# A change to a kernel

A Trainium2 kernel in Tile. Each change is traced through the code before it is run; then its result is given, and at the end why.

## The inputs

The reference program's inputs, by name, type and shape:

~~~text
L0_attn_x: float32 [4, 1024, 256]
L0_attn_w_qkv: float32 [768, 256]
L0_attn_w_proj: float32 [256, 256]
L0_attn_b_proj: float32 [256]
L0_attn_q_gamma: float32 [16]
L0_attn_q_beta: float32 [16]
L0_attn_k_gamma: float32 [16]
L0_attn_k_beta: float32 [16]
L0_ffn_w_gate: int32 [768, 256]
L0_ffn_w_up: int32 [768, 256]
L0_ffn_w_down: int32 [256, 768]
L1_attn_w_qkv: float32 [256, 768]
L1_attn_w_out: float32 [256, 256]
L1_attn_head_scales: float32 [8]
L1_ffn_norm_weight: float32 [256]
L1_ffn_router_weight: float32 [16, 256]
L1_ffn_router_bias: float32 [16]
L1_ffn_fc1_weight: float32 [12, 1024, 256]
L1_ffn_fc1_bias: float32 [12, 1024]
L1_ffn_fc2_weight: float32 [12, 256, 1024]
L1_ffn_fc2_bias: float32 [12, 256]
L1_ffn_constant_vectors: float32 [2, 256]
~~~

## The kernel

This version passes the check below. Parts that the changes do not touch are left out, as marked.

~~~python
from contextlib import ExitStack
import numpy as np
import concourse.bass as bass
import concourse.tile as tile
from concourse import mybir
from concourse._compat import with_exitstack
from concourse.masks import make_identity
F32 = mybir.dt.float32
BF16 = mybir.dt.bfloat16
I32 = mybir.dt.int32
AF = mybir.ActivationFunctionType
ALU = mybir.AluOpType
AX = mybir.AxisListType
PSUM = bass.MemoryType.PSUM
DRAM = bass.MemoryType.DRAM
P = 128
B, S, C = 4, 1024, 256
N = B * S
NT = N // P
TB = S // P
# ... lines 21 to 23 left out
FF1, E, EM, CAP = 1024, 16, 12, 512
ECH = CAP // P
NSLOT = EM * CAP
ROW = C + 4
NEG = -1.0e30
@with_exitstack
def postln_layers_kernel(ctx: ExitStack, tc: tile.TileContext, a: dict, out: bass.AP):
    nc = tc.nc
    const = ctx.enter_context(tc.tile_pool(name="const", bufs=1))
    dram = ctx.enter_context(tc.tile_pool(name="dram", bufs=1, space=DRAM))
    ident = const.tile([P, P], F32, name="ident")
    make_identity(nc, ident)
    mask_w = const.tile([P, 512], BF16, name="mask_w")
    nc.gpsimd.memset(mask_w, 0.0)
    nc.gpsimd.affine_select(
        out=mask_w[:, 384:512],
        in_=mask_w[:, 384:512],
        pattern=[[-1, P]],
        compare_op=ALU.is_ge,
        fill=NEG,
        base=0,
        channel_multiplier=1,
    )
    masked = const.tile([P, 512], BF16, name="masked")
    neg_half = const.tile([P, 1], F32, name="neg_half")
    nc.gpsimd.memset(neg_half, -0.5)
    ident_h = const.tile([P, P], BF16, name="ident_h")
    nc.vector.tensor_copy(ident_h, ident)
    ones_h = const.tile([P, P], BF16, name="ones_h")
# ... lines 53 to 59 stand in the diff
        out=before, in_=before, pattern=[[1, P]], compare_op=ALU.is_gt, fill=0.0, base=0, channel_multiplier=-1
    )
    ones = const.tile([P, P], F32, name="ones")
    nc.gpsimd.memset(ones, 1.0)
    eidx_i = const.tile([P, E], I32, name="eidx_i")
    nc.gpsimd.iota(eidx_i, pattern=[[1, E]], base=-E, channel_multiplier=0)
# ... lines 66 to 72 stand in the diff
    count = const.tile([P, E], F32, name="count")
    nc.gpsimd.memset(count, 0.0)
    spacer = const.tile([P, 1], F32, name="spacer")
    spacer2 = const.tile([P, 1], F32, name="spacer2")
    def transpose_to(dst, src, pool, name, copy):
        n = dst.shape[1]
        pt = pool.tile([P, 512], F32, tag="m", name=name)
        for i in range(n):
            nc.tensor.transpose(pt[:, i * P : (i + 1) * P], src(i), ident)
        copy(dst, pt[:, : n * P].rearrange("p (n q) -> p n q", n=n))
    def inv_std(work, var, n, name, rs=None):
        if rs is None:
            rs = work.tile([P, n], F32, tag="rstd", bufs=4, name=f"rs_{name}")
        nc.gpsimd.tensor_scalar(rs, var, 1e-5, None, ALU.add)
        nc.gpsimd.tensor_tensor(rs, rs, neg_half.to_broadcast([P, n]), ALU.pow)
        return rs
    def normalise(x, mean, rs):
        nc.vector.tensor_scalar(x, x, mean, rs, ALU.subtract, ALU.mult)
    with ExitStack() as main:
# ... lines 92 to 98 left out
        ordered = ExitStack()
        ordered.enter_context(tc.manual_schedule())
        due = []
        now_at = [0]
        def later(n, fn):
            due.append((now_at[0] + n, fn))
# ... lines 105 to 121 left out
        def load_ahead():
            b, j, name = xin_next.pop(0)
            t = fa.tile([P, 2, 256], F32, tag="xin", bufs=2, name=f"xin{name}_{b}_{j}")
            lo = b * S + j * 256
            nc.sync.dma_start(t, a["xT"][:, lo : lo + 256].rearrange("(c p) n -> p c n", p=P))
            xin_here.append(((b, j, name), t))
        def take_xin(b, j, name):
            key, t = xin_here.pop(0)
# ... lines 130 to 133 left out
        w0 = fa.tile([P, 2, 3 * C], F32, name="w0")
# ... lines 135 to 150 left out
        nc.scalar.dma_start(gam.rearrange("p s d -> p (s d)"), a["gamma"].partition_broadcast(P))
        bet = act.tile([P, 2, D0], F32, tag="avs", bufs=2, name="bet")
        nc.scalar.dma_start(bet.rearrange("p s d -> p (s d)"), a["beta"].partition_broadcast(P))
        nc.scalar.activation(spacer, neg_half, AF.Sqrt, scale=-1.0)
        wsum0 = act.tile([P, 2, 16], F32, tag="hT", bufs=1, name="wsum0")
        def centre(pr):
            w4 = w0[:, :, pr * 256 : (pr + 1) * 256].rearrange("p c (h d) -> p c h d", h=16)
            nc.vector.tensor_reduce(wsum0, w4, AX.X, ALU.add)
            nc.vector.tensor_scalar_mul(wsum0, wsum0, -1.0 / D0)
            nc.vector.tensor_tensor(w4, w4, wsum0.unsqueeze(3).to_broadcast([P, 2, 16, D0]), ALU.add)
# ... lines 161 to 165 left out
        for s in range(2):
            k = float(D0) ** -0.5 if s == 0 else 1.0
            c_, s_, b_ = [fa.tile([P, TB, D0], F32, name=f"rope_{n}_{s}") for n in ("gc", "gs", "bt")]
            x_ = fa.tile([P, TB, D0], F32, tag="tmpz", bufs=1, name=f"rope_x_{s}")
            for dst, vec, m in ((c_, gam, k * D0**0.5), (b_, bet, k)):
                nc.vector.tensor_tensor(dst, cosT, vec[:, s : s + 1, :].to_broadcast([P, TB, D0]), ALU.mult)
                nc.vector.tensor_scalar_mul(dst, dst, m)
            for dst, vec, m in ((s_, gam, k * D0**0.5), (x_, bet, k)):
                for to, of in swaps:
                    nc.vector.tensor_tensor(
                        dst[:, :, to], sinT[:, :, to], vec[:, s : s + 1, of].to_broadcast([P, TB, half]), ALU.mult
                    )
                nc.vector.tensor_scalar_mul(dst, dst, m)
            nc.vector.tensor_tensor(b_, b_, x_, ALU.add)
            gc.append(c_)
            gs.append(s_)
            bt.append(b_)
        tokq = []
        for i in range(2):
            tok = fa.tile([P, TB, 4, 32], F32, name=f"tokq_{i}")
            nc.gpsimd.memset(tok, 0.0)
            tokq.append(tok)
# ... lines 188 to 195 left out
        def project_qk(pr):
# ... lines 197 to 201 left out
            def roots(lo, hi):
                r = flat[:, lo:hi]
# ... lines 204 to 206 left out
            def piece(j, big):
# ... lines 208 to 219 left out
                nc.scalar.copy(xr[:, 2 * j : 2 * j + 2].rearrange("p t s h d -> p (t s h d)"), ps)
                def sums():
                    nc.vector.tensor_reduce(
                        flat[:, j * 32 : (j + 1) * 32], sq.rearrange("p (h d) -> p h d", d=D0), AX.X, ALU.add
# ... lines 224 to 233 left out
        def project_v(b):
            def piece(j, big):
# ... lines 236 to 248 left out
                nc.scalar.copy(va0[:, 2 * j : 2 * j + 2, :, 0:D0], ps.rearrange("p (t h d) -> p t h d", t=2, h=H0))
            return [lambda big, j=j: piece(j, big) for j in range(4)]
        qk_d, ss_d, v_d = {}, {}, {}
        for b in range(1, B):
            v_d[b] = dram.tile([P, TB * C], F32, name=f"v_d{b}")
# ... lines 254 to 261 left out
        def stash_qk(b, pr):
            kept = {}
            def piece(j, i, big):
# ... lines 265 to 272 left out
                nc.scalar.copy(x[:, i * 256 : (i + 1) * 256], ps[:, 0:256])
                if i == 0:
                    return
                def squares():
                    sq = act.tile([P, 512], F32, tag="q1", bufs=G1, name=f"sqs_{b}_{pr}_{j}")
                    nc.gpsimd.tensor_tensor(sq, x, x, ALU.mult)
                    ss = kept["ss"][:, j * 32 : (j + 1) * 32]
                    later(1, lambda: nc.vector.tensor_reduce(ss, sq.rearrange("p (h d) -> p h d", d=D0), AX.X, ALU.add))
# ... lines 281 to 287 left out
        def stash_v(b):
            kept = {}
            def piece(j, i, big):
# ... lines 291 to 296 left out
                nc.scalar.copy(x[:, i * 256 : (i + 1) * 256], ps[:, 0:256])
# ... lines 298 to 300 left out
        def load_heads(b, pr):
# ... lines 302 to 307 left out
            def roots(k):
                if k == 0:
                    nc.gpsimd.tensor_scalar(flat, flat, D0 * 1e-6, None, ALU.add)
# ... lines 311 to 314 left out
        def load_v(b):
            def piece(j):
                x = fa.tile([P, 2, 256], F32, tag="xin", bufs=2, name=f"vl_{b}_{j}")
                nc.sync.dma_start(x.rearrange("p c n -> p (c n)"), v_d[b][:, j * 512 : (j + 1) * 512])
                to = va0[:, 2 * j : 2 * j + 2, :, 0:D0]
                later(2, lambda: nc.scalar.copy(to, x.rearrange("p t (h d) -> p t h d", h=H0)))
            return [lambda j=j: piece(j) for j in range(4)]
        class Maxima:
            def __init__(self, b, g, engines=None):
# ... lines 324 to 329 left out
                def rotate(s, u):
                    eng, to_tok = engines[s, u], (self.tok, tokk)[s]
                    ts = slice(4 * u, 4 * u + 4)
                    x = xr[:, ts, s, hs, :]
                    if eng is nc.gpsimd:
# ... lines 335 to 337 left out
                    pool, tag = (fa, "tmpz") if eng is nc.gpsimd else (act, "sg")
                    z = pool.tile([P, 4, 4, D0], F32, tag=tag, bufs=1, name=f"z0_{b}_{g}_{s}_{u}")
                    if (s, u) == (0, 0):
                        eng.memset(self.tok[:, :, :, 16:17], 0.0)
                    for to, of in swaps:
                        eng.tensor_tensor(z[:, :, :, to], x[:, :, :, of], over_heads(gs[s][:, :, to], ts), ALU.mult)
                        yield
                    eng.tensor_tensor(y, x, over_heads(gc[s], ts), ALU.mult)
                    yield
                    eng.tensor_tensor(y, y, z, ALU.add)
                    yield
                    eng.tensor_tensor(y, y, ss[:, ts, s, hs].unsqueeze(3).to_broadcast([P, 4, 4, D0]), ALU.mult)
                    yield
                    eng.tensor_tensor(to_tok[:, ts, :, 0:D0], y, over_heads(bt[s], ts), ALU.add)
# ... lines 352 to 364 left out
            def turn(self, s, u, big=False, name=""):
# ... lines 366 to 371 left out
                nc.scalar.copy((self.kT if s else self.qT)[:, u * 512 : (u + 1) * 512], pt)
# ... lines 373 to 382 left out
            def close(self, u):
                ts = slice(4 * u, 4 * u + 4)
                nc.vector.tensor_tensor(
                    self.tok[:, ts, :, 16], self.part[:, ts, 0, :], self.part[:, ts, 1, :], ALU.min
                )
        class Attend:
# ... lines 389 to 404 left out
            def values(self, i):
# ... lines 406 to 416 left out
                if kt == TB - 1:
                    self.avs[qb] = act.tile([P, 512], F32, tag="avs", bufs=2, name=f"avs0_{self.b}_{self.g}_{qb}")
                    nc.scalar.copy(self.avs[qb], self.av)
            def unload(self, qb, big=False):
# ... lines 421 to 426 left out
                nc.vector.tensor_tensor(
# ... lines 428 to 432 left out
                    ALU.mult,
                )
        xs = {}
        def load_x(b, t):
            x = act.tile([P, C], F32, tag="x", bufs=2 * TB, name=f"x_{b}_{t}")
            nc.sync.dma_start(x, a["x"][(b * TB + t) * P : (b * TB + t + 1) * P, :])
            xs[b, t] = x
            later(4, lambda x=x: nc.gpsimd.tensor_tensor(x, x, b0p, ALU.add))
# ... lines 441 to 443 left out
        def add_residual(b, t, ps, name):
            if t % 2 == 0:
                mvs[b] = act.tile([P, 2, 2], F32, tag="mv", bufs=4, name=f"mv_{name}_{b}_{t}")
            x, mv = xs[b, t], mvs[b]
            nc.vector.tensor_tensor(x, ps, x, ALU.add)
            st = act.tile([P, 6], F32, tag="bnst", bufs=4, name=f"st_{name}_{b}_{t}")
            nc.vector.bn_stats(st, x)
            nc.vector.bn_aggr(mv[:, t % 2], st)
            if t % 2:
                key = (b, t // 2)
                def root():
                    rs = inv_std(act, mv[:, :, 1], 2, f"{name}_{b}_{t}")
                    if name == "a1":
# ... lines 457 to 459 left out
                        nc.gpsimd.tensor_tensor(rr, rs, rs, ALU.mult)
                        nc.gpsimd.tensor_tensor(rr, rr, mv[:, :, 1], ALU.mult)
                        inv_std(act, rr, 2, f"rms_{b}_{t}", rr)
                    def rows():
                        for i in range(2):
                            normalise(xs[b, t - 1 + i], mv[:, i, 0:1], rs[:, i : i + 1])
                        open_rows.discard(key)
                    later(1, rows)
                open_rows.add(key)
# ... lines 469 to 478 left out
        def out_project0(b):
            oTs = {}
            def turn(h, c, big):
                if c == 0:
                    oTs[h] = act.tile([P, 2, 512], F32, tag="hT", bufs=1, name=f"oTa0_{b}_{h}")
# ... lines 484 to 488 left out
                nc.scalar.copy(oTs[h][:, c, :], pt)
# ... lines 490 to 504 left out
        def turn_x(b, j, name, big):
# ... lines 506 to 512 left out
            nc.scalar.copy(d.rearrange("p c n -> p (c n)"), pt)
            return d
        def ffn0(b):
            xT, hT = {}, {}
            def turn(j, big):
                xT[j] = turn_x(b, j, "f", big)
            def gate_up(j, f, big):
                if f == 0:
                    hT[j] = act.tile([P, FF0 // P, 256], F32, tag="hT", bufs=1, name=f"hT_{b}_{j}")
                ps = bank(f"gu_{b}_{j}_{f}", big)
                for i, w in enumerate((wg, wu)):
# ... lines 524 to 532 left out
                nc.scalar.activation(sg, ps[:, 0:256], AF.Tanh, scale=0.5)
                nc.vector.scalar_tensor_tensor(sg, sg, 1.0, ps[:, 0:256], ALU.add, ALU.mult)
                nc.vector.tensor_tensor(hT[j][:, f, :], ps[:, 256:512], sg, ALU.mult)
            def down(j, i, big):
                dn = bank(f"dn_{b}_{j}_{i}", big)
                for f in range(FF0 // P):
                    nc.tensor.matmul(
                        dn[:, :C],
                        hT[j][:, f, i * P : (i + 1) * P],
# ... lines 542 to 545 left out
                add_residual(b, 2 * j + i, dn[:, :C], "f")
            out = [lambda big: turn(0, big)]
            for j in range(4):
                out += [lambda big, j=j, f=f: gate_up(j, f, big) for f in range(FF0 // P)]
                if j < 3:
                    out.append(lambda big, j=j: turn(j + 1, big))
# ... lines 552 to 554 left out
        def late_tile(b, shape, dt, tag, bufs, name):
            if b < B - 2:
                return act.tile(shape, dt, tag=tag, bufs=1, name=name)
            return tail.tile(shape, dt, tag=tag, bufs=bufs, name=name)
        def route(b):
# ... lines 560 to 562 left out
            def logits(j, big):
# ... lines 564 to 575 left out
                routed.add((b, j))
                for i in range(2):
                    t = 2 * j + i
                    nc.vector.scalar_tensor_tensor(
                        lgs[b][:, t, :], pl[:, i * E : (i + 1) * E], rrs[b][:, t : t + 1], rb, ALU.mult, ALU.add
                    )
            tu, lo = [[lambda big, j=j, f=f: f(j, big) for j in range(4)] for f in (turn, logits)]
            return tu, lo
        def dispatch(b, big, part=None):
            n = TB if part is None else TB // 2
            first = 0 if part is None else part * n
            name = f"{b}" if part is None else f"{b}{'ab'[part]}"
            v = {}
            def small(key, w=n, dt=F32):
                v[key] = act.tile([P, w], dt, tag=f"v_{key}", bufs=1, name=f"{key}_{name}")
                return v[key]
            def over_e(t):
                return t.unsqueeze(2).to_broadcast([P, n, E])
            def logits():
                return lgs[b][:, first : first + n, :]
            eidx_b = eidx.unsqueeze(1).to_broadcast([P, n, E])
            rows = slice(b * TB + first, b * TB + first + n)
            def choose(k):
# ... lines 599 to 605 stand in the diff
                        v[key] = act.tile([P, 2, n], F32, tag=f"v_{key}", bufs=1, name=f"{key}_{name}")
                g, i, o = v["g"][:, k], v["ei"][:, k], v["oh", k]
                nc.vector.tensor_reduce(g, lg, AX.X, ALU.max)
                nc.vector.tensor_tensor(o, lg, over_e(g), ALU.is_equal)
                nc.vector.tensor_tensor(o, o, eidx_b, ALU.mult)
                nc.vector.tensor_reduce(i, o, AX.X, ALU.min)
                nc.vector.tensor_tensor(o, eidx_b, over_e(i), ALU.is_equal)
                if k == 0:
                    nc.vector.scalar_tensor_tensor(lg, o, NEG, lg, ALU.mult, ALU.add)
                else:
                    nc.vector.tensor_tensor(v["w"][:, 1], g, v["g"][:, 0], ALU.subtract)
                    nc.vector.memset(v["w"][:, 0], 1.0)
                    nc.scalar.activation(v["w"][:, 1], v["w"][:, 1], AF.Exp)
            def queue():
                both, cum = v["both"], v["cum"]
                nc.vector.tensor_tensor(both, v["oh", 0], v["oh", 1], ALU.add)
                nc.vector.tensor_copy(cum[:, 0], count)
                for t in range(n):
                    nc.vector.tensor_tensor(cum[:, t + 1] if t + 1 < n else count, cum[:, t], both[:, t], ALU.add)
            def prepare():
                ei, none = v["ei"], none_f[:, :, rows]
                nc.vector.tensor_scalar(v["step"], ei, -float(EM), None, ALU.is_ge)
                nc.vector.tensor_scalar(v["at"], ei, float(CAP), float(NSLOT), ALU.mult, ALU.add)
                nc.vector.tensor_tensor(v["at"], v["at"], none, ALU.subtract)
                v["meta"] = meta = act.tile([P, n, 4], F32, tag="v_meta", bufs=1, name=f"meta_{name}")
                nc.vector.tensor_copy(meta[:, :, 0], ei[:, 0])
                nc.vector.tensor_copy(meta[:, :, 3].bitcast(I32), tok_i[:, rows])
            def positions():
                v["pos"] = pos = bank(f"pos_{name}", big)[:, : n * E]
                nc.tensor.matmul(pos, before, v["both"].rearrange("p t e -> p (t e)"), start=True, stop=False)
                nc.tensor.matmul(pos, ones, v["cum"].rearrange("p t e -> p (t e)"), start=False, stop=True)
            def places():
                nc.vector.tensor_copy(v["both"].rearrange("p t e -> p (t e)"), v["pos"])
            def slots():
                pk, keep, w = v["pk"], v["keep"], v["w"]
                none = none_f[:, :, rows]
                for k, scr in enumerate((logits(), v["cum"])):
                    nc.vector.tensor_tensor(scr, v["both"], v["oh", k], ALU.mult)
                    nc.vector.tensor_reduce(pk[:, k], scr, AX.X, ALU.add)
                nc.vector.tensor_scalar(keep, pk, float(CAP), None, ALU.is_lt)
                nc.vector.tensor_tensor(w, w, keep, ALU.mult)
                nc.vector.tensor_tensor(keep, keep, v["step"], ALU.mult)
                nc.vector.tensor_tensor(pk, pk, v["at"], ALU.add)
                nc.vector.tensor_tensor(pk, pk, keep, ALU.mult)
                v["si"] = si = act.tile([P, 2, n], I32, tag="v_si", bufs=2, name=f"si_{name}")
                nc.vector.tensor_tensor(si, pk, none, ALU.add)
            def weights():
                gs, gz, w, meta = small("gs"), small("gz"), v["w"], v["meta"]
                nc.vector.tensor_tensor(gs, w[:, 0], w[:, 1], ALU.add)
                nc.vector.tensor_scalar(gz, gs, 0.0, None, ALU.is_le)
                nc.vector.tensor_tensor(gs, gs, gz, ALU.add)
                nc.vector.reciprocal(gs, gs)
                nc.vector.tensor_tensor(w, w, gs.unsqueeze(1).to_broadcast([P, 2, n]), ALU.mult)
                nc.vector.tensor_tensor(meta[:, :, 1], w[:, 0], w[:, 1], ALU.subtract)
                nc.vector.tensor_copy(meta[:, :, 2], w[:, 1])
            def shares():
                v["we"] = we = act.tile([P, n, 3], F32, tag="v_we", bufs=3, name=f"we_{name}")
                wo = v["oh", 1][:, :, 1:4]
                for k, t in enumerate((we, wo)):
                    nc.vector.tensor_tensor(
                        t, v["oh", k][:, :, 1:4], v["w"][:, k].unsqueeze(2).to_broadcast([P, n, 3]), ALU.mult
                    )
                nc.vector.tensor_tensor(we, we, wo, ALU.add)
                if b < B - 2:
                    v["cv"] = fa.tile([P, 2, C], F32, tag="xin", bufs=2, name=f"cv_{name}")
                else:
                    v["cv"] = cvs
                    return
# ... lines 674 to 680 stand in the diff
                nc.vector.scalar_tensor_tensor(
                    staged(t // 2)[:, t % 2, 0:C], xs[b, u], rrs[b][:, u : u + 1], nw, ALU.mult, ALU.mult
                )
            def ends(i):
                nc.vector.tensor_copy(staged(i)[:, :, C:ROW], v["meta"][:, 2 * i : 2 * i + 2, :])
            def send(t):
                for k in range(2):
                    nc.gpsimd.memset(spacer, 0.0)
                    ins = nc.gpsimd.indirect_dma_start(
                        out=disp_d,
                        out_offset=bass.IndirectOffsetOnAxis(ap=v["si"][:, k, t : t + 1], axis=0),
                        in_=v["st", t // 2][:, t % 2, :],
                        in_offset=None,
                    )
                    for other in sent:
                        tc.declare_no_dep(ins.ins, other, reason="different rows")
                    sent.append(ins.ins)
            def base(t, k):
                x, u = xs[b, first + t], first + t
                vec = v["cv"][:, k - 1] if k else v["st", t // 2][:, t % 2, 0:C]
                nc.vector.scalar_tensor_tensor(x, vec, v["we"][:, t, k : k + 1], x, ALU.mult, ALU.add)
                if k == 2:
                    based.append(nc.sync.dma_start(acc_rows[:, b * TB + u, :], x).ins)
# ... lines 704 to 708 left out
            bases = [[lambda t=t, k=k: base(t, k) for k in range(3)] for t in range(n)]
# ... lines 710 to 712 left out
            if b < B - 2:
                out += [at_once(queue, prepare), at_once(positions, places), slots, at_once(weights, shares)]
                for t in range(n):
                    out.append(rows_[t] if t % 2 else at_once(ends_[t // 2], rows_[t]))
# ... lines 717 to 720 left out
        sent, based = [], []
        must = mybir.DependencyInfo(mybir.DependencyClass.Sync, mybir.DependencyReason.DATA)
        def load_rows(e, dm):
            n = ECH if e else 1
            for c in range(0, ECH, n):
                lo = e * CAP + c * P
                ins = nc.sync.dma_start(
                    dm[:, c : c + n], disp_d[lo : lo + n * P, :].rearrange("(c p) d -> p c d", p=P)
                )
                for other in sent:
                    tc.add_manual_dep(ins.ins, other.name, must, reason="rows of all tokens")
        qTs, kTs, va1 = {}, {}, {}
        def project1(b):
            xT = {}
            def turn(j, big):
                if j == 0:
# ... lines 737 to 739 left out
                    va1[b] = act.tile([P, TB, C], F32, tag="va1", bufs=1, name=f"va1_{b}")
                xT[j] = turn_x(b, j, "a", big)
            def piece(j, s, big):
# ... lines 743 to 750 left out
                if s == 2:
                    nc.scalar.copy(va1[b][:, 2 * j : 2 * j + 2, :].rearrange("p t c -> p (t c)"), ps)
                else:
                    for g in range(G1):
                        to = (qTs, kTs)[s][b, g][:, j * 256 : (j + 1) * 256]
                        nc.scalar.copy(to, ps[:, g * 256 : (g + 1) * 256])
            out = []
            for j in range(4):
                out.append(lambda big, j=j: turn(j, big))
# ... lines 760 to 762 left out
        class Maxima1:
# ... lines 764 to 767 left out
            def unit(self, t, u):
# ... lines 769 to 781 left out
                for h in range(4):
                    part = self.part[:, t, u, h : h + 1]
                    if diag:
                        nc.vector.tensor_tensor_reduce(
                            masked[:, :n], scs[h][:, :n], mask_w[:, 512 - n :], -1.0, -NEG, ALU.add, ALU.min, part
# ... lines 787 to 789 left out
            def split(self, u):
# ... lines 791 to 794 left out
                for k in range(3):
                    nc.vector.tensor_copy(nm3[:, :, :, k], m)
                    if k < 2:
                        nc.vector.tensor_tensor(m, m, nm3[:, :, :, k], ALU.subtract)
# ... lines 799 to 805 left out
        class Attend1:
            def __init__(self, m, oT):
                self.m, self.oT, self.b, self.g, self.pes = m, oT, m.b, m.g, {}
            def scores(self, i):
# ... lines 810 to 825 left out
                for hp in range(2):
# ... lines 827 to 829 left out
                    if kt >= 4 * qb:
                        d = pe[:, :, off : off + P]
                        nc.gpsimd.affine_select(
                            out=d,
                            in_=d,
                            pattern=[[0, 2], [1, P]],
                            compare_op=ALU.is_ge,
                            fill=0.0,
                            base=0,
                            channel_multiplier=-1,
                        )
                    pes.append(pe)
                self.pes[i] = pes
            def values(self, i):
# ... lines 844 to 850 left out
                for k, av in enumerate(self.av):
# ... lines 852 to 860 left out
                if kt == 4 * qb + 3:
# ... lines 862 to 865 left out
                    nc.scalar.copy(rc, self.av[1])
                    nc.scalar.copy(vs, self.av[0])
                    def divide(k):
                        q = slice(k * P, (k + 1) * P)
                        nc.vector.reciprocal(rc[:, q], rc[:, q])
                        to = self.oT[:, self.g, qb * 512 + k * P : qb * 512 + (k + 1) * P]
                        nc.gpsimd.tensor_tensor(to, vs[:, q], rc[:, q], ALU.mult)
# ... lines 873 to 876 left out
        def first_units(b):
            oq0[b] = act.tile([P, TB, C], F32, tag="oq", bufs=2, name=f"oq0_{b}")
            last = None
            for g in range(G0):
# ... lines 881 to 883 left out
                for i in range(16):
                    for hp in range(2):
# ... lines 886 to 893 left out
                        if hp == 0:
                            if i > 0:
                                at.values(i - 1)
                            elif last is not None:
                                last.values(15)
                            if i == 3:
                                groups[n].turn(0, 1, name="a")
                            if i == 5 and last is not None:
                                last.unload(1)
# ... lines 903 to 908 left out
                    if i == 0:
                        groups[n].close(1)
# ... lines 911 to 915 left out
                    if i == 8 and mx is not None:
                        mx.close(0)
                    yield
                last = at
            last.values(15)
            def end(big):
                last.unload(1, big)
            ends[b] = end
        def second_units(b):
# ... lines 925 to 932 left out
            last, to_turn = None, []
            for n in many:
                sc = scores.pop(0) if len(ahead) < 19 else None
                turns, to_turn = to_turn, []
                todo = [ahead.pop(0) for _ in range(n)]
                def maxima():
                    h, g, k = todo.pop(0)
                    mx[g].unit(*halves[h][k])
                    if k == len(halves[h]) - 1:
                        mx[g].split(h)
                        to_turn.append((g, h))
# ... lines 944 to 948 left out
                if last is not None:
                    at[last[0]].values(last[1])
                last = sc
# ... lines 952 to 957 left out
            at[last[0]].values(last[1])
        def weave(units, n, pieces, big, mid=(), at=0, side=(), side_at=0, rate=1):
            mid, side = list(mid), list(side)
            done, total = 0, len(pieces) + len(mid)
            for u, _ in enumerate(units):
                tick()
                for _ in range(rate if u >= side_at else 0):
                    if side:
                        side.pop(0)()
                if u >= at and mid:
                    mid.pop(0)(big)
                    done += 1
                    continue
                left = len(pieces)
                while left and (done < total * (u + 1) // n):
                    pieces.pop(0)(big)
                    done, left = done + 1, left - 1
# ... lines 975 to 980 left out
        def straight(pieces):
            for k, piece in enumerate(pieces):
# ... lines 983 to 985 left out
        first = project_qk(0)
        straight(first[:2])
# ... lines 988 to 991 left out
        straight(first[2:])
# ... lines 993 to 1000 left out
        b0p = wp.tile([P, C], F32, name="b0p")
        nc.sync.dma_start(b0p, a["b0p"].partition_broadcast(P))
        w0p = wp.tile([P, 2, C], F32, name="w0p")
        nc.sync.dma_start(w0p, a["w0p"].rearrange("(c p) f -> p c f", p=P))
        def dequant(src, name, n, scale):
            w = wp.tile([P, n, 2 * FF0 // n], F32, name=name)
            parts = []
            def load():
                wi = act.tile([P, n, 2 * FF0 // n], I32, tag="hT", bufs=1, name=f"{name}_i")
                nc.sync.dma_start(wi, a[src].rearrange("(c p) f -> p c f", p=P))
                parts.append(wi.rearrange("p c f -> p (c f)"))
            def convert(k):
# ... lines 1013 to 1015 left out
                later(1, lambda: nc.vector.tensor_scalar_mul(wf, wf, scale))
# ... lines 1017 to 1020 left out
        w1k = wp.tile([P, 2, C], F32, name="w1k")
        nc.sync.dma_start(w1k, a["w1k"].rearrange("(c p) f -> p c f", p=P))
        w1v = wp.tile([P, 2, C], F32, name="w1v")
        nc.sync.dma_start(w1v, a["w1v"].rearrange("(c p) f -> p c f", p=P))
        w1o = wp.tile([P, 2, C], F32, name="w1o")
        nc.sync.dma_start(w1o, a["w1o"].rearrange("(c p) f -> p c f", p=P))
        dirs = wp.tile([P, H1, 3], F32, name="dirs")
        nc.sync.dma_start(dirs.rearrange("p h d -> p (h d)"), a["dirs"].partition_broadcast(P))
        hsc = wp.tile([P, H1], F32, name="hsc")
        nc.sync.dma_start(hsc, a["hs"].partition_broadcast(P))
# ... lines 1031 to 1033 left out
        def geometric(c):
            if c == 0:
                nc.vector.tensor_tensor(dhs, dirs, hsc.unsqueeze(2).to_broadcast([P, H1, 3]), ALU.mult)
            nc.vector.tensor_tensor(wdir, w1q[:, c, :, 0:3], dirs, ALU.mult)
            nc.vector.tensor_reduce(wsum, wdir, AX.X, ALU.add)
            nc.vector.tensor_tensor(wdir, dhs, wsum.unsqueeze(2).to_broadcast([P, H1, 3]), ALU.mult)
            nc.vector.tensor_scalar_mul(w1q[:, c], w1q[:, c], float(D1) ** -0.5)
            nc.vector.tensor_tensor(w1q[:, c, :, 0:3], w1q[:, c, :, 0:3], wdir, ALU.add)
# ... lines 1042 to 1044 left out
        nc.sync.dma_start(rb, a["rb"].partition_broadcast(P))
        nwc = wp.tile([P, 2], F32, name="nwc")
        nc.sync.dma_start(nwc, a["nwc"])
        nw = wp.tile([P, C], F32, name="nw")
        nc.sync.dma_start(nw, a["nw"].partition_broadcast(P))
        def router():
            nc.vector.tensor_tensor(wr, wr, nwc.unsqueeze(2).to_broadcast([P, 2, E]), ALU.mult)
        empty = {}
        def empty_slots(e):
            if e < 0:
                empty["z"] = z = act.tile([P, ECH, ROW], F32, tag="hT", bufs=1, name="empty")
                nc.gpsimd.memset(z, 0.0)
                none = act.tile([P, ECH], I32, tag="v_none", bufs=1, name="none")
                nc.gpsimd.iota(none, pattern=[[P, ECH]], base=N, channel_multiplier=1)
                nc.gpsimd.tensor_copy(z[:, :, ROW - 1].bitcast(I32), none)
            elif e < EM:
                to = disp_d[e * CAP : (e + 1) * CAP, :].rearrange("(c p) d -> p c d", p=P)
                nc.scalar.dma_start(to, empty["z"])
            else:
                rest = acc_d[N : N + CAP, :].rearrange("(c p) d -> p c d", p=P)
                based.append(nc.sync.dma_start(rest, empty["z"][:, :, 0:C]).ins)
# ... lines 1066 to 1070 left out
        for k, i in enumerate((0, 2, 4, 6, 1, 3, 5, 7, *range(8, 16))):
# ... lines 1072 to 1079 left out
            if k == 8:
                groups[0].close(0)
# ... lines 1082 to 1086 left out
            if 8 <= k < 12:
                second.pop(0)(True)
            else:
                early.pop(0)(False)
        prep = [lambda t=t: load_x(0, t) for t in range(TB)] + [lambda: geometric(0), lambda: geometric(1), router]
        prep += [lambda: empty_slots(-1)] + [lambda: None] * 3 + [lambda e=e: empty_slots(e) for e in range(EM + 1)]
# ... lines 1093 to 1101 left out
        def second_end(b):
            tu, lo = route(b)
            out = [wait] * 3 + out_project1(b) + [wait, tu[0], wait]
            return out + [lo[0], tu[1], wait, lo[1], tu[2], wait, lo[2], tu[3], wait, lo[3]]
        cut = 19
# ... lines 1107 to 1134 left out
        only_first.close()
        mw = ctx.enter_context(tc.tile_pool(name="mw", bufs=1, side="right"))
        tail = ctx.enter_context(tc.tile_pool(name="tail", bufs=1, side="right"))
        def load_expert(e, engine):
            f1 = mw.tile([P, 2, FF1], F32, tag="f1", bufs=2, name=f"f1_{e}")
            nc.sync.dma_start(f1, a["fc1"][e].rearrange("(c p) f -> p c f", p=P))
            f2 = mw.tile([P, FF1 // P, C], F32, tag="f2", bufs=2, name=f"f2_{e}")
            engine.dma_start(f2, a["fc2"][e].rearrange("(c p) f -> p c f", p=P))
            return f1, f2
        loaded = [load_expert(e, nc.sync) for e in range(2)]
        cvs = tail.tile([P, 2, C], F32, name="cvs")
        nc.sync.dma_start(cvs.rearrange("p k c -> p (k c)"), a["cv"].partition_broadcast(P))
        b1 = mw.tile([P, EM, FF1 // P], F32, name="b1")
        nc.sync.dma_start(b1.rearrange("p e f -> p (e f)"), a["b1"])
        b2 = mw.tile([P, EM, C], F32, name="b2")
        nc.sync.dma_start(b2.rearrange("p e c -> p (e c)"), a["b2"].partition_broadcast(P))
        weave(second_units(2), 29, first_end(3) + ffn0(3), True)
        out2, (tu2, lo2) = out_project1(2), route(2)
        proj, out3, (tu, lo) = project1(3), out_project1(3), route(3)
# ... lines 1154 to 1179 left out
        for u, step in enumerate(sends2):
            plan[18 + u].append(step)
        for u, step in enumerate(sums2[1:]):
            plan[20 + u // 3].append(step)
        for u, p in ((16, out3[0]), (17, out3[1]), (19, tu[0]), (20, lo[0]), (20, tu[1]), (21, lo[1])):
            plan[u].append(lambda p=p: p(True))
# ... lines 1186 to 1192 left out
        for u, _ in enumerate(second_units(3)):
            tick()
            for fn in plan[u]:
                fn()
        for _ in range(3):
            tick()
        out3[2](True)
        tick()
        out3[3](True)
        tick()
        tu[2](True)
        tick()
        lo[2](True)
        tu[3](True)
        lo[3](True)
        assert not due
        steps, rows, ends_, sends, sums = dispatch(3, True, 1)
        for step in sends3[1:] + steps[:5] + rows[:1] + steps[5:] + ends_ + rows[1:] + sends:
            step()
        nc.scalar.activation(spacer2, ones[:, 0:1], AF.Gelu)
        dm0 = tail.tile([P, ECH, ROW], F32, name="dm0")
# ... lines 1214 to 1235 stand in the diff
            transpose_to(
                dmT[:, c, :].rearrange("p (n q) -> p n q", n=ECH),
# ... lines 1238 to 1245 stand in the diff
                for c in range(2):
                    nc.tensor.matmul(
                        ph[:, i * CAP : (i + 1) * CAP],
                        f1[:, c, (f + i) * P : (f + i + 1) * P],
                        dmT[:, c, :],
                        start=c == 0,
                        stop=c == 1,
                    )
            for i in range(2):
# ... lines 1255 to 1319 stand in the diff
    half = D0 // 2
    inv_freq = f(1.0) / np.power(f(10000.0), np.arange(half, dtype=f) / f(half))
    ang = np.outer(np.arange(S, dtype=f), inv_freq).astype(f)
    cos, sin = np.cos(ang).astype(f), np.sin(ang).astype(f)
    dirs = np.array([[(h >> 2 & 1) * 2 - 1, (h >> 1 & 1) * 2 - 1, (h & 1) * 2 - 1] for h in range(H1)], f)
    dirs = (dirs / np.sqrt(f(3.0))).astype(f)
    w1 = np.asarray(i["L1_attn_w_qkv"])
    w0 = np.asarray(i["L0_attn_w_qkv"]).T
    w0 = np.concatenate([w0[:, k : k + C // 2] for k in (0, C, C // 2, C + C // 2)] + [w0[:, 2 * C :]], 1)
    arrays = {
        "x": x,
        "xT": x.T,
        "w0qkv": w0,
        "w0p": np.asarray(i["L0_attn_w_proj"]).T,
        "b0p": np.asarray(i["L0_attn_b_proj"]),
        "gamma": np.concatenate([np.asarray(i["L0_attn_q_gamma"]), np.asarray(i["L0_attn_k_gamma"])]),
        "beta": np.concatenate([np.asarray(i["L0_attn_q_beta"]), np.asarray(i["L0_attn_k_beta"])]),
        "cos": np.concatenate([cos, cos], 1),
# ... lines 1338 to 1341 left out
        "w1q": w1[:, :C],
        "w1k": w1[:, C : 2 * C],
        "w1v": w1[:, 2 * C :],
# ... lines 1345 to 1352 left out
        "b1": np.asarray(i["L1_ffn_fc1_bias"]).reshape(EM, FF1 // P, P).transpose(2, 0, 1).reshape(P, -1),
# ... lines 1354 to 1358 left out
def kernel(**inputs):
# ... lines 1360 to 1367 left out
    out = nc.dram_tensor("out_0", (N, C), F32, kind="ExternalOutput").ap()
# ... lines 1369 to 1371 left out
    return r.results[0]["out_0"].reshape(B, S, C)
~~~

## The check

Each version is built for the chip and then run in the instruction-level simulator with its race detector on. The run must end, and the outputs must be finite and agree with the reference within bounds. A version can fail by a data race, a semaphore race, a deadlock, NaN or inf, wrong values, a read of memory that it has not written, or a refusal by the build. The simulator fills memory that was never written with NaN and refuses most reads of bytes that still belong to an earlier tile. Tile gives a tile its slot at its first write; tiles of one tag take their slots in the order in which the code first writes them, while other ready work may be reordered; a deadlock over slots is found when the kernel is built. The race detector takes semaphore waits and drains, with what follows from them, as order. Queue order serves between TensorE's matmuls and transposes, except in the row-tile case below; on another engine it does not order a compute instruction's write after an earlier compute instruction's read, whatever the distance. It also counts as data races, when nothing orders them, two engines on one PSUM bank and 32-partition quadrant, reads included; two matmuls from different row tiles of one tiling mode into one bank and quadrant; and two Pool instructions in which different Q7 cores both read or both write the same 16 partitions, the cores being counted from each operand's start partition. A wait on an engine's compute instruction covers its earlier compute instructions. Most reads of SBUF or PSUM bytes last written under another tensor's name are refused, padding included.

## Change 1, to the kernel above

~~~diff
--- before.py
+++ after.py
@@ -53,7 +53,7 @@
     nc.gpsimd.memset(ones_h, 1.0)
     disp_d = dram.tile([NSLOT + 2 * N, ROW], F32, name="disp_d")
     acc_d = dram.tile([N + CAP, C], F32, name="acc_d")
-    acc_rows = acc_d[0:N, :].rearrange("(p t) d -> p t d", t=NT)
+    acc_rows = acc_d[0:N, :].rearrange("(t p) d -> p t d", p=P)
     before = const.tile([P, P], F32, name="before")
     nc.gpsimd.memset(before, 1.0)
     nc.gpsimd.affine_select(
@@ -66,7 +66,7 @@
     eidx = const.tile([P, E], F32, name="eidx")
     nc.vector.tensor_copy(eidx, eidx_i)
     tok_i = const.tile([P, NT], I32, name="tok_i")
-    nc.gpsimd.iota(tok_i, pattern=[[1, NT]], base=0, channel_multiplier=NT)
+    nc.gpsimd.iota(tok_i, pattern=[[P, NT]], base=0, channel_multiplier=1)
     none_f = const.tile([P, 2, NT], F32, name="none_f")
     for k in range(2):
         nc.vector.tensor_scalar_add(none_f[:, k], tok_i, float(NSLOT + k * N))
@@ -599,7 +599,7 @@
                 assert (b, (first + n) // 2 - 1) in routed
                 lg = logits()
                 if k == 0:
-                    t = late_tile(b, [P, 2, ROW], F32, "xn", 12, f"oh_{name}").rearrange("p i d -> p (i d)")
+                    t = late_tile(b, [P, 2, ROW], F32, "xn", 10, f"oh_{name}").rearrange("p i d -> p (i d)")
                     for i, key in enumerate((("oh", 0), ("oh", 1), "both", "cum")):
                         v[key] = t[:, i * n * E : (i + 1) * n * E].rearrange("p (t e) -> p t e", t=n)
                     for key in ("g", "ei", "pk", "keep", "w", "step", "at"):
@@ -674,7 +674,7 @@
                 nc.sync.dma_start(v["cv"].rearrange("p k c -> p (k c)"), a["cv"].partition_broadcast(P))
             def staged(i):
                 if ("st", i) not in v:
-                    v["st", i] = late_tile(b, [P, 2, ROW], F32, "xn", 12, f"row_{name}_{i}")
+                    v["st", i] = late_tile(b, [P, 2, ROW], F32, "xn", 10, f"row_{name}_{i}")
                 return v["st", i]
             def row(t):
                 u = first + t
@@ -1214,22 +1214,67 @@
         load_rows(0, dm0)
         for step in sums3[1:] + sums:
             step()
-        ordered.close()
     ps_big = ctx.enter_context(tc.tile_pool(name="ps_ph", bufs=2, space=PSUM))
     ps_av = ctx.enter_context(tc.tile_pool(name="ps_py", bufs=2, space=PSUM))
     ps_m = ctx.enter_context(tc.tile_pool(name="ps_pt", bufs=2, space=PSUM))
     mo = ctx.enter_context(tc.tile_pool(name="mo", bufs=1))
+    GRP = 4
+    stored, normed = [], []
+    def load_result(t0):
+        x = mo.tile([P, GRP, C], F32, tag="xo", bufs=NT // GRP, name=f"xo_{t0}")
+        ins = nc.sync.dma_start(x, acc_rows[:, t0 : t0 + GRP, :])
+        for other in added[EM - 2]:
+            tc.add_manual_dep(ins.ins, other.name, must, reason="the experts' rows")
+        return x
+    def moments(x, mv, name):
+        st = mo.tile([P, 6], F32, tag="bnst", bufs=4, name=f"st_o_{name}")
+        nc.vector.bn_stats(st, x)
+        nc.vector.bn_aggr(mv, st)
+    def statistics(x, t0):
+        mv = mo.tile([P, GRP, 2], F32, tag="mvo", bufs=4, name=f"mvo_{t0}")
+        for t in range(GRP):
+            moments(x[:, t], mv[:, t], t0 + t)
+        rs = inv_std(mo, mv[:, :, 1], GRP, f"o_{t0}")
+        sh = mo.tile([P, GRP], F32, tag="sho", bufs=4, name=f"sho_{t0}")
+        nc.gpsimd.tensor_scalar(sh, mv[:, :, 0], -1.0, None, ALU.mult)
+        nc.gpsimd.tensor_tensor(sh, sh, rs, ALU.mult)
+        normed.append((x, mv, rs, sh, t0))
+    def finish():
+        x, mv, rs, sh, t0 = normed.pop(0)
+        for t in range(GRP):
+            if t == GRP - 1:
+                normalise(x[:, t], mv[:, t, 0:1], rs[:, t : t + 1])
+            else:
+                nc.scalar.activation(x[:, t], x[:, t], AF.Identity, bias=sh[:, t : t + 1], scale=rs[:, t : t + 1])
+        to = out[t0 * P : (t0 + GRP) * P, :].rearrange("(t p) d -> p t d", p=P)
+        stored.append(nc.sync.dma_start(to, x).ins)
+    def fill_empty(e, dm):
+        one = mo.tile([P, ROW], F32, tag="one", bufs=1, name=f"one_{e}")
+        ins = nc.sync.dma_start(one, disp_d[e * CAP, :].partition_broadcast(P))
+        for other in sent:
+            tc.add_manual_dep(ins.ins, other.name, must, reason="rows of all tokens")
+        to, gap, away = [mo.tile([P, ECH], F32, tag=n, bufs=1, name=f"{n}_{e}") for n in ("to", "gap", "away")]
+        first = mo.tile([P, 1], F32, tag="first", bufs=1, name=f"first_{e}")
+        to_i = mo.tile([P, ECH], I32, tag="to_i", bufs=2, name=f"to_i_{e}")
+        nc.vector.tensor_copy(first, one[:, C + 3 : C + 4].bitcast(I32))
+        nc.vector.tensor_scalar(first, first, float(N - 1), None, ALU.min)
+        nc.vector.tensor_copy(to, dm[:, :, C + 3].bitcast(I32))
+        nc.vector.tensor_scalar(gap, to, float(N), None, ALU.is_ge)
+        for c in range(ECH):
+            nc.vector.scalar_tensor_tensor(
+                dm[:, c, : C + 3], one[:, : C + 3], gap[:, c : c + 1], dm[:, c, : C + 3], ALU.mult, ALU.add
+            )
+        nc.vector.tensor_scalar(away, to, first, -1.0, ALU.subtract, ALU.mult)
+        nc.vector.tensor_tensor(away, away, gap, ALU.mult)
+        nc.vector.tensor_tensor(to_i, to, away, ALU.add)
+        return to_i
     added = [[]]
-    rows = [dm0]
-    for e in range(EM):
-        f1, f2 = loaded[e]
+    rows, dmTs, ws = {0: dm0}, {}, {}
+    def turn_rows(e):
         dm = rows[e]
-        dmT = mo.tile([P, 2, CAP], F32, tag="dmT", bufs=2, name=f"dmT_{e}")
-        hT = mo.tile([P, FF1 // P, CAP], F32, tag="hTm", bufs=2, name=f"hTm_{e}")
-        if e + 1 < EM:
-            rows.append(mo.tile([P, ECH, ROW], F32, tag="dm", bufs=2, name=f"dm_{e + 1}"))
-            load_rows(e + 1, rows[-1])
-        w = mo.tile([P, ECH], F32, tag="w", bufs=2, name=f"w_{e}")
+        pool, tag = (mo, dict(tag="dmT", bufs=2)) if e else (tail, {})
+        dmTs[e] = dmT = pool.tile([P, 2, CAP], F32, name=f"dmT_{e}", **tag)
+        ws[e] = w = mo.tile([P, ECH], F32, tag="w", bufs=2, name=f"w_{e}")
         nc.vector.scalar_tensor_tensor(w, dm[:, :, C], float(e - EM), dm[:, :, C + 1], ALU.is_equal, ALU.mult)
         nc.vector.tensor_tensor(w, w, dm[:, :, C + 2], ALU.add)
         for c in range(2):
@@ -1238,8 +1283,41 @@
                 lambda i: dm[:, i, c * P : (c + 1) * P],
                 ps_m,
                 f"ptd_{e}_{c}",
-                nc.any.tensor_copy if e else nc.scalar.copy,
+                nc.scalar.copy,
             )
+    placed = []
+    def place(e, c):
+        nc.gpsimd.memset(spacer, 0.0)
+        ins = nc.gpsimd.indirect_dma_start(
+            out=out,
+            out_offset=bass.IndirectOffsetOnAxis(ap=to_is[e][:, c : c + 1], axis=0),
+            in_=xls[e][:, c, :],
+            in_offset=None,
+        )
+        for other in stored + placed[-1:]:
+            tc.add_manual_dep(ins.ins, other.name, must, reason="the rows' last form")
+        placed.append(ins.ins)
+    to_is, xls = {}, {}
+    turn_rows(0)
+    for e in range(EM):
+        last = e == EM - 1
+        near = e >= EM - 2
+        f1, f2 = loaded[e]
+        dm, dmT = rows[e], dmTs[e]
+        hT = mo.tile([P, FF1 // P, CAP], F32, tag="hTm", bufs=2, name=f"hTm_{e}")
+        if near:
+            xls[e] = mo.tile([P, ECH, C], F32, tag="xl", bufs=2, name=f"xl_{e}")
+            for c in range(ECH):
+                ins = nc.gpsimd.indirect_dma_start(
+                    out=xls[e][:, c, :],
+                    out_offset=None,
+                    in_=acc_d,
+                    in_offset=bass.IndirectOffsetOnAxis(ap=to_is[e][:, c : c + 1], axis=0),
+                )
+                for other in added[e]:
+                    tc.add_manual_dep(ins.ins, other.name, must, reason="the same rows")
+        if near and not last:
+            xo = [load_result(t0) for t0 in range(0, NT, GRP)]
         for f in range(0, FF1 // P, 2):
             ph = ps_big.tile([P, S], F32, tag="big", name=f"ph_{e}_{f}")
             for i in range(2):
@@ -1255,65 +1333,60 @@
                 nc.scalar.activation(
                     hT[:, f + i, :], ph[:, i * CAP : (i + 1) * CAP], AF.Gelu, bias=b1[:, e, f + i : f + i + 1]
                 )
+            if f == 0 and not last:
+                if 0 < e:
+                    loaded.append(load_expert(e + 1, nc.scalar))
+                rows[e + 1] = mo.tile([P, ECH, ROW], F32, tag="dm", bufs=2, name=f"dm_{e + 1}")
+                load_rows(e + 1, rows[e + 1])
+        if e >= EM - 3 and not last:
+            to_is[e + 1] = fill_empty(e + 1, rows[e + 1])
+        if near and not last:
+            for k, x in enumerate(xo):
+                statistics(x, k * GRP)
+                if k:
+                    finish()
+            finish()
         yo = mo.tile([P, ECH, C], F32, tag="yo", bufs=2, name=f"yo_{e}")
         added.append([])
         for c in range(ECH):
+            if c == ECH - 1 and not last:
+                turn_rows(e + 1)
             py = ps_av.tile([P, 512], F32, tag="av", name=f"py_{e}_{c}")
             for f in range(FF1 // P):
                 nc.tensor.matmul(py[:, :C], hT[:, f, c * P : (c + 1) * P], f2[:, f, :], start=f == 0, stop=f == FF1 // P - 1)
+            w = ws[e][:, c : c + 1]
             nc.vector.tensor_tensor(yo[:, c, :], py[:, :C], b2[:, e, :], ALU.add)
-            nc.vector.tensor_scalar_mul(yo[:, c, :], yo[:, c, :], w[:, c : c + 1])
-            ins = nc.gpsimd.indirect_dma_start(
-                out=acc_d,
-                out_offset=bass.IndirectOffsetOnAxis(ap=dm[:, c, C + 3 : C + 4].bitcast(I32), axis=0),
-                in_=yo[:, c, :],
-                in_offset=None,
-                compute_op=ALU.add,
-            )
-            for other in added[e + 1]:
-                tc.declare_no_dep(ins.ins, other, reason="different rows")
-            for other in added[e] if e else based:
-                tc.add_manual_dep(ins.ins, other.name, must, reason="the same rows")
-            added[e + 1].append(ins.ins)
-        if e + 2 < EM:
-            loaded.append(load_expert(e + 2, nc.scalar))
-    GRP = 4
-    xo = []
-    for t0 in range(0, NT, GRP):
-        x = mo.tile([P, GRP, C], F32, tag="xo", bufs=NT // GRP, name=f"xo_{t0}")
-        ins = nc.sync.dma_start(x, acc_rows[:, t0 : t0 + GRP, :])
-        for other in added[EM]:
-            tc.add_manual_dep(ins.ins, other.name, must, reason="all experts' rows")
-        xo.append(x)
-    done = []
-    def finish(x, mv, rs, sh, t0):
-        last = t0 + GRP == NT
-        for t in range(GRP):
-            if t == GRP - 1 or (last and t % 2):
-                normalise(x[:, t], mv[:, t, 0:1], rs[:, t : t + 1])
-            else:
-                nc.scalar.activation(x[:, t], x[:, t], AF.Identity, bias=sh[:, t : t + 1], scale=rs[:, t : t + 1])
-            if t % 2 and last:
-                lo = t0 + t - 1
-                eng = nc.sync if t == 1 else nc.scalar
-                eng.dma_start(out[lo * P : (lo + 2) * P, :].rearrange("(t p) d -> p t d", p=P), x[:, t - 1 : t + 1])
-        if not last:
-            nc.sync.dma_start(out[t0 * P : (t0 + GRP) * P, :].rearrange("(t p) d -> p t d", p=P), x)
-    for k, x in enumerate(xo):
-        t0 = k * GRP
-        mv = mo.tile([P, GRP, 2], F32, tag="mvo", bufs=4, name=f"mvo_{t0}")
-        for t in range(GRP):
-            st = mo.tile([P, 6], F32, tag="bnst", bufs=4, name=f"st_o_{t0 + t}")
-            nc.vector.bn_stats(st, x[:, t])
-            nc.vector.bn_aggr(mv[:, t], st)
-        rs = inv_std(mo, mv[:, :, 1], GRP, f"o_{t0}")
-        sh = mo.tile([P, GRP], F32, tag="sho", bufs=4, name=f"sho_{t0}")
-        nc.gpsimd.tensor_scalar(sh, mv[:, :, 0], -1.0, None, ALU.mult)
-        nc.gpsimd.tensor_tensor(sh, sh, rs, ALU.mult)
-        done.append((x, mv, rs, sh, t0))
-        if len(done) > 1:
-            finish(*done.pop(0))
-    finish(*done.pop())
+            if not last:
+                nc.vector.tensor_scalar_mul(yo[:, c, :], yo[:, c, :], w)
+                nc.gpsimd.memset(spacer, 0.0)
+                ins = nc.gpsimd.indirect_dma_start(
+                    out=acc_d,
+                    out_offset=bass.IndirectOffsetOnAxis(ap=dm[:, c, C + 3 : C + 4].bitcast(I32), axis=0),
+                    in_=yo[:, c, :],
+                    in_offset=None,
+                    compute_op=ALU.add,
+                )
+                for other in added[e + 1]:
+                    tc.declare_no_dep(ins.ins, other, reason="different rows")
+                for other in added[e] if e else based:
+                    tc.add_manual_dep(ins.ins, other.name, must, reason="the same rows")
+                added[e + 1].append(ins.ins)
+            if near:
+                x = xls[e][:, c, :]
+                if last:
+                    nc.vector.scalar_tensor_tensor(x, yo[:, c, :], w, x, ALU.mult, ALU.add)
+                else:
+                    nc.vector.tensor_tensor(x, yo[:, c, :], x, ALU.add)
+                mv = mo.tile([P, 2], F32, tag="mvl", bufs=2, name=f"mvl_{e}_{c}")
+                moments(x, mv, f"{e}_{c}")
+                rs = inv_std(mo, mv[:, 1:2], 1, f"l_{e}_{c}")
+                normalise(x, mv[:, 0:1], rs)
+                if last:
+                    place(e, c)
+        if near and not last:
+            for c in range(ECH):
+                place(e, c)
+    ordered.close()
 def _arrays(i):
     f = np.float32
     x = np.asarray(i["L0_attn_x"]).reshape(N, C)
~~~

### Trace

1. Hunks in order.
 - `acc_rows` goes from `(p t)` to `(t p)`. It is a DRAM view of `acc_d`.
 - `tok_i` iota becomes `t*128 + p`.
 - Tag `xn` in pool `tail` drops from 12 to 10 slots, at two call sites.
 - `ordered.close()` moves to the end, so manual order now covers the expert loop.
 - New helpers: `load_result`, `moments`, `statistics`, `fill_empty`, `turn_rows`, `place`; `finish` is rewritten. New tiles in `mo`: `one`, `to`, `gap`, `away`, `first`, `to_i`, `xl`, `mvl`. `dmT_0` goes to `tail`.
 - The last two experts gather rows of `acc_d`, finish them on chip and scatter them to `out`.
 - The weight and `dm` loads move to `f == 0`; the old result loop goes.

2. Token numbering. `load_x` reads rows `(b*TB+t)*P + p`. `base` writes `acc_rows[:, b*TB+u, :]`, now row `(b*TB+u)*128+p`. `tok_i[:, rows]` holds the same number, and `meta[..., 3]` carries it. `load_result` reads `acc_rows[:, t0:t0+4]`, and the store uses `(t p)` over the same rows. `none_f` values remain distinct, 6144 to 14335, inside `NSLOT + 2*N` = 14336. All four agree, and token numbers are now rows of `out`.

3. `xn` with 10 slots. A part dispatch has n=4: one `oh` tile plus two staged rows, 3 tiles. A full one has 1+4=5. Batches 2 and 3 together make 11 or 12 tiles, so one or two slots are reused, by `dispatch(3, True, 1)`. Could that first write wait on a later read? The oldest tiles are batch 2's `oh`, last read in `shares`, and possibly its first staged row, last read by its send and by `base(t, 0)`. The printed `plan[18 + u]` and `plan[20 + u // 3]` run inside `second_units(3)`, before `dispatch(3, True, 1)` is called. Some plan lines are left out, but the printed part gives no backward wait.

4. Space. `tail`: two slots of 2·260·4 = 2080 B go (4160), `dmT_0` adds 2·512·4 = 4096. The net is −64 B, so the peak beside `act` does not rise. `mo` gains `xl` 2·4096 and `one` 1040 plus small tiles, about 9.4 KiB. `mo` comes to about 100 KB (`hTm` 32768, `xo` 32768, `dmT` 8192, `dm` 8320, `yo` 8192, the new ones), `mw` about 45 KB, `tail` about 31 KB, and `const` is small. That lies well below the roughly 208 KiB the Trainium skill's SBUF page gives. PSUM: 2·2 + 2 + 2 = 8 banks, unchanged.

5. Loads under manual order. `loaded` starts with experts 0 and 1; at e=1, `load_expert(2, nc.scalar)` appends entry 2; at e=10 entry 11. `f1_{e+1}` takes the slot of `f1_{e-1}`, read in the previous expert's first loop. `f2_{e+1}` takes that of `f2_{e-1}`, last read by `py_{e-1}_3`, earlier on TensorE. ACT waits there after the first two gelus of e. Does TensorE need ACT to reach `py_{e-1}_3`? It needs the gelus of e-1 that fill `hT`, and the transposes ahead of it need the copies of `turn_rows(e-1)`, all issued on ACT earlier. No cycle.
 `dm_{e+1}` takes the slot of `dm_{e-1}`, last read as indices by the adds of e-1, already issued. `dmT_{e+1}` and `ws[e+1]` replace entries of e-1, while `ws[e]` stays live for c=3. Two slots suffice.

6. `fill_empty`, e=9 makes `to_is[10]`, e=10 makes `to_is[11]`; both run before `turn_rows(e + 1)` at c=3. `one` is row 0 of the expert, loaded after all of `sent`. Empty slots hold zeros and number `N + c*128 + p`, from `empty_slots`. `gap` is 1 there; `dm[:, c, :C+3]` becomes 0 + `one`, and column `C+3` is left alone. `away` = (first − to)·gap, so `to_i` is `first` in a gap and `to` elsewhere. If the expert is empty, `first` is capped at N−1 and the weight is 0, as `0 == e - EM` is false. Every index is below N, so gather and scatter remain in bounds. Operands: `first` is a [P,1] fp32 pointer scalar with an immediate beside it; legal for VectorE.

7. Duplicate indices. A gap repeats row `first` within one scatter, or in another chunk. The Trainium skill's DMA page says a repeated row of a plain scatter keeps one writer's data. Each writer has the same activations, weight and gathered row, so the data agree. Chunks are chained by `placed[-1:]`. For the accumulating add of e=10 the indices are `dm[..., C+3]`, unaltered, hence unique (gap rows go to `acc_d[N:]`, never gathered).

8. Values. At e=10, `added[10]` holds the adds of expert 9, each waiting on expert 8's, and so on back to `based`. Gather and `load_result` (`added[EM - 2]`) see experts 0 to 9. Rows of neither last expert are final. Expert 10 places gathered + `yo`; a token also in expert 11 is gathered again after `added[11]`, has `yo*w` added and is placed later through the chain. An empty expert 11 rewrites token N−1 with its full sum. The results agree.

9. Order on `acc_d`. Could the adds of e=10 overtake the gathers and the eight `xo` reads? No manual dependency names these readers. `acc_d` is a Tile DRAM tile, and access history covers write after read; the `declare_no_dep` calls show that indirect writes are tracked. Add c=0 therefore waits on the readers. Should adds c=1..3 lose that edge through the excluded add, they issue behind c=0's wait on the Pool queue, and a wait precedes dispatch. The suspicion closes on tracking plus that wait.

10. Order on `out`. `finish` runs eight times before the first `place` (seven in the loop, one after), so `stored` is complete. `place` adds `must` edges to all of `stored` and to the previous scatter.

11. Small tags in the result path. `statistics(k)` is followed by `finish(k-1)`: at most two of four `mvo`, `sho` and `rstd` slots are pending. `xo` has 8 slots for 8 tiles. `xl`: two tiles, two slots. In the c loop at e=10, Pool sees add c, then `inv_std` c; VectorE sees `yo`, x, moments, normalise. Each wait points to an earlier instruction on the other queue. At e=11, gathers follow `place(10, 3)` and wait for `added[11]`, issued before. No cycle.

12. Pool neighbours. `spacer` memsets start at partition 0 and cover 128 partitions, so each core keeps its own 16. `inv_std` operands also start at partition 0. The gathers' index tiles are written by VectorE, and Tile emits that wait. No mismatch of cores appears.

13. Weighing. No certain fault was found. The riskiest new access is the pair of whole-`acc_d` readers at e=10 against expert 10's adds, closed by the tracked dependency on add c=0 and the Pool queue's wait. Next come the repeated rows in a scatter, closed by equal data, and the reused `xn` slots, whose placement is partly left out. The forecast is a pass, with a race as the most likely alternative.

Verdict before the run: it passes the check (chance of passing: 77 in 100).

### Result

The version passed the check.

## Why change 1 passed

A near version failed with a data race:

~~~text
RaceCondition: Single-core race (core 0)
WRITE(out_0) without proper synchronization with prior op WRITE(out_0) that updates DMASW0_49 to 240, but this WRITE only waited on DMASW0_49 >= 224. Both are SDMA packets (numbered per (queue, engine) ring, over the whole run, in the order their producers registered them): prior is packet #112 on SWDGE queue 0 (qPoolDynamic) engine 0; current is packets on SWDGE queue 0 (qPoolDynamic) engines 8,9,10,11,12,13,14,15 (#114 on engine 0): one is a single packet on engine 0 and the other is sprayed over several engines, of which that one is not known to move, alone, the bytes both touch, so no ring [cut]
[cut]
~~~

From that version to this one (the hunks that bear on the fault; 4 others are left out):

~~~diff
--- before.py
+++ after.py
@@ -1286,21 +1286,36 @@
                 nc.scalar.copy,
             )
+    placed = []
+    def place(e, c):
+        nc.gpsimd.memset(spacer, 0.0)
+        ins = nc.gpsimd.indirect_dma_start(
+            out=out,
+            out_offset=bass.IndirectOffsetOnAxis(ap=to_is[e][:, c : c + 1], axis=0),
+            in_=xls[e][:, c, :],
+            in_offset=None,
+        )
+        for other in stored + placed[-1:]:
+            tc.add_manual_dep(ins.ins, other.name, must, reason="the rows' last form")
+        placed.append(ins.ins)
+    to_is, xls = {}, {}
     turn_rows(0)
     for e in range(EM):
         last = e == EM - 1
+        near = e >= EM - 2
         f1, f2 = loaded[e]
         dm, dmT = rows[e], dmTs[e]
         hT = mo.tile([P, FF1 // P, CAP], F32, tag="hTm", bufs=2, name=f"hTm_{e}")
-        if last:
-            xl = mo.tile([P, ECH, C], F32, name="xl")
+        if near:
+            xls[e] = mo.tile([P, ECH, C], F32, tag="xl", bufs=2, name=f"xl_{e}")
             for c in range(ECH):
                 ins = nc.gpsimd.indirect_dma_start(
-                    out=xl[:, c, :],
+                    out=xls[e][:, c, :],
                     out_offset=None,
                     in_=acc_d,
-                    in_offset=bass.IndirectOffsetOnAxis(ap=to_i[:, c : c + 1], axis=0),
+                    in_offset=bass.IndirectOffsetOnAxis(ap=to_is[e][:, c : c + 1], axis=0),
                 )
                 for other in added[e]:
                     tc.add_manual_dep(ins.ins, other.name, must, reason="the same rows")
+        if near and not last:
             xo = [load_result(t0) for t0 in range(0, NT, GRP)]
         for f in range(0, FF1 // P, 2):
@@ -1340,44 +1357,34 @@
             w = ws[e][:, c : c + 1]
             nc.vector.tensor_tensor(yo[:, c, :], py[:, :C], b2[:, e, :], ALU.add)
-            if last:
-                x = xl[:, c, :]
-                nc.vector.scalar_tensor_tensor(x, yo[:, c, :], w, x, ALU.mult, ALU.add)
-                mv = mo.tile([P, 2], F32, tag="mvl", bufs=2, name=f"mvl_{c}")
-                moments(x, mv, f"l{c}")
-                rs = inv_std(mo, mv[:, 1:2], 1, f"l_{c}")
+            if not last:
+                nc.vector.tensor_scalar_mul(yo[:, c, :], yo[:, c, :], w)
+                nc.gpsimd.memset(spacer, 0.0)
+                ins = nc.gpsimd.indirect_dma_start(
+                    out=acc_d,
+                    out_offset=bass.IndirectOffsetOnAxis(ap=dm[:, c, C + 3 : C + 4].bitcast(I32), axis=0),
+                    in_=yo[:, c, :],
+                    in_offset=None,
+                    compute_op=ALU.add,
+                )
+                for other in added[e + 1]:
+                    tc.declare_no_dep(ins.ins, other, reason="different rows")
+                for other in added[e] if e else based:
+                    tc.add_manual_dep(ins.ins, other.name, must, reason="the same rows")
+                added[e + 1].append(ins.ins)
+            if near:
+                x = xls[e][:, c, :]
+                if last:
+                    nc.vector.scalar_tensor_tensor(x, yo[:, c, :], w, x, ALU.mult, ALU.add)
+                else:
+                    nc.vector.tensor_tensor(x, yo[:, c, :], x, ALU.add)
+                mv = mo.tile([P, 2], F32, tag="mvl", bufs=2, name=f"mvl_{e}_{c}")
+                moments(x, mv, f"{e}_{c}")
+                rs = inv_std(mo, mv[:, 1:2], 1, f"l_{e}_{c}")
                 normalise(x, mv[:, 0:1], rs)
-                if c < 2:
-                    statistics(xo[6 + c], (6 + c) * GRP)
-                    finish()
-                if c == 1:
-                    finish()
-                continue
-            nc.vector.tensor_scalar_mul(yo[:, c, :], yo[:, c, :], w)
-            nc.gpsimd.memset(spacer, 0.0)
-            ins = nc.gpsimd.indirect_dma_start(
-                out=acc_d,
-                out_offset=bass.IndirectOffsetOnAxis(ap=dm[:, c, C + 3 : C + 4].bitcast(I32), axis=0),
-                in_=yo[:, c, :],
-                in_offset=None,
-                compute_op=ALU.add,
-            )
-            for other in added[e + 1]:
-                tc.declare_no_dep(ins.ins, other, reason="different rows")
-            for other in added[e] if e else based:
-                tc.add_manual_dep(ins.ins, other.name, must, reason="the same rows")
-            added[e + 1].append(ins.ins)
-    for c in range(ECH):
-        nc.gpsimd.memset(spacer, 0.0)
-        ins = nc.gpsimd.indirect_dma_start(
-            out=out,
-            out_offset=bass.IndirectOffsetOnAxis(ap=to_i[:, c : c + 1], axis=0),
-            in_=xl[:, c, :],
-            in_offset=None,
-        )
-        for other in stored:
-            tc.add_manual_dep(ins.ins, other.name, must, reason="the rows' last form")
-        for other in added[EM]:
-            tc.declare_no_dep(ins.ins, other, reason="different rows, or the same values")
-        added[EM].append(ins.ins)
+                if last:
+                    place(e, c)
+        if near and not last:
+            for c in range(ECH):
+                place(e, c)
     ordered.close()
 def _arrays(i):
~~~

The easiest place to break is the scatters into `out`. `fill_empty` turns every gap slot's index into `first`, so chunks of one expert can write the same row. A token of both last experts is also written twice, first without and then with expert 11's share.

Here the order is written out by `for other in stored + placed[-1:]:` with `must`, then `placed.append(ins.ins)`, and no `declare_no_dep` releases the scatters from each other. Each scatter waits on the one before it and on all eight result stores.

Of the other writes of `out`, the near version's scatters waited only on `stored`. They were released from each other by `tc.declare_no_dep(... reason="different rows, or the same values")` over `added[EM]`. Its message names two writes of `out_0` on `qPoolDynamic`: the prior one takes `DMASW0_49` to 240, the later one waited only for 224. The only Pool-queue writes of `out` are these scatters. The pair is not named; likely two chunks sharing row `first`.

The deciding rule is in the Trainium skill's DMA page: a shared queue or engine does not order two DMAs, only the completion semaphore does. The message, which is cut, rules out ring order for this pair alone. In the near version the overlapping rows held equal bytes, so a wrong value there is doubtful (the run shows only the race, no output). In this version the rows of experts 10 and 11 differ, so the order carries the value.

On a chip. No chip run of this version is shown, and a pass in the simulator leaves that open.

The trace in hindsight. Steps 7 and 10 decided it: repeated row `first`, chunks "chained by `placed[-1:]`", and `must` edges to `stored`; the near message shows what releasing the scatters from each other by `tc.declare_no_dep` costs. Recounted: finishes 7 + 1 = 8, `xn` tiles 11 or 12 for 10 slots, 4160 − 4096 = 64 B saved, PSUM 4 + 2 + 2 = 8 banks. Step 13 ranked the `acc_d` readers above the scatters, though the shown failure lay in the scatters. Step 9 rested partly on a guess about excluded adds, and step 3 on left-out plan lines. The pass settles, for the simulator, that the reused `xn` slots neither deadlock nor race and that expert 10's adds are ordered after the readers.

To carry over. When indirect scatters may repeat a row, across chunks or experts, check that each waits on the previous scatter's completion; equal values or a shared queue do not excuse a declared absence of dependency.
